# A change to a kernel

A Trainium2 kernel in Tile for eight cores. Each change is traced through the code before it is run; then its result is given, and at the end why.

## The inputs

From the reference program:

~~~python
kernel_name = 'mk_prb_d2_jaxref_r4_7aa8d6'
~~~

The reference program's inputs, by name, type and shape, before any split over the cores:

~~~text
L0_attn_x: bfloat16 [2, 2048, 256]
L0_attn_w_qkv: bfloat16 [256, 768]
L0_attn_w_out: bfloat16 [256, 256]
L0_ffn_w1: bfloat16 [1024, 256]
L0_ffn_b1: bfloat16 [1024]
L0_ffn_w2: bfloat16 [256, 1024]
L0_ffn_b2: bfloat16 [256]
L1_attn_time_mix_k: bfloat16 [256]
L1_attn_time_mix_v: bfloat16 [256]
L1_attn_time_mix_r: bfloat16 [256]
L1_attn_W_k: bfloat16 [256, 256]
L1_attn_W_v: bfloat16 [256, 256]
L1_attn_W_r: bfloat16 [256, 256]
L1_attn_W_o: bfloat16 [256, 256]
L1_attn_time_decay: bfloat16 [256]
L1_attn_time_first: bfloat16 [256]
L1_ffn_router: bfloat16 [256, 8]
L1_ffn_experts_gate: bfloat16 [8, 256, 128]
L1_ffn_experts_up: bfloat16 [8, 256, 128]
L1_ffn_experts_down: bfloat16 [8, 128, 256]
L1_ffn_shared_gate: bfloat16 [256, 256]
L1_ffn_shared_up: bfloat16 [256, 256]
L1_ffn_shared_down: bfloat16 [256, 256]
~~~

## The kernel

This version passes the check below.

~~~python
import numpy as np
import ml_dtypes
import concourse.bass as bass
import concourse.tile as tile
from concourse import mybir
F32 = mybir.dt.float32
BF = mybir.dt.bfloat16
I32 = mybir.dt.int32
ALU = mybir.AluOpType
ACTF = mybir.ActivationFunctionType
P = 128
NCH = 4
CH = 512
BLK = 128
HB = BLK + 1
SL = 130
GROUPS = [list(range(8))]
NEG = -1.0e30
def input_shard_spec():
    return {"L0_attn_x": ("core_a", None, None)}
def _tables():
    T, D = 2048, 16
    inv = 1.0 / (10000.0 ** (np.arange(0, D, 2, dtype=np.float32) / np.float32(D)))
    fr = np.outer(np.arange(T, dtype=np.float32), inv.astype(np.float32)).astype(np.float32)
    cos, sin = np.cos(fr).T, np.sin(fr).T
    c16 = np.repeat(cos, 2, axis=0)
    s16 = np.repeat(sin, 2, axis=0).copy()
    s16[0::2] *= -1.0
    tq = np.tile(np.concatenate([c16, s16], 0), (4, 1))
    tc_ = np.tile(c16, (8, 1))
    ts_ = np.tile(s16, (8, 1))
    return [np.ascontiguousarray(a).astype(ml_dtypes.bfloat16) for a in (tq, tc_, ts_)]
def kernel(tc, ins, outs):
    nc = tc.nc
    out = outs[0]
    V, S, G, PE, SY = nc.vector, nc.scalar, nc.gpsimd, nc.tensor, nc.sync
    pid = nc.partition_id()
    grp = pid // 4
    j = pid % 4
    tq_d, tc_d, ts_d = [nc.inline_tensor(a, name=n) for a, n in zip(_tables(), ("ropeq", "ropec", "ropes"))]
    ident_np = np.eye(P, dtype=np.float32).astype(ml_dtypes.bfloat16)
    tri_np = np.triu(np.ones((P, P), np.float32)).astype(ml_dtypes.bfloat16)
    cst_d = nc.inline_tensor(np.concatenate([ident_np, tri_np, np.ones((P, P), ml_dtypes.bfloat16) * ml_dtypes.bfloat16(1.0 / 256)], 1), name="cst")
    hm_np = np.ones((8, P, 4), np.float32)
    hm_np[0, :, 0] = 0.0
    hm_np[4, :, 0] = 0.0
    hm_d = nc.inline_tensor(hm_np, name="hmask")
    x = ins["L0_attn_x"][0]
    from contextlib import ExitStack
    ctx = ExitStack()
    with ctx:
        cp = ctx.enter_context(tc.sbuf_pool(name="const", bufs=1))
        wk = ctx.enter_context(tc.sbuf_pool(name="work", bufs=2))
        pp = ctx.enter_context(tc.sbuf_pool(name="probs", bufs=5))
        ps_s = ctx.enter_context(tc.psum_pool(name="ps_s", bufs=2))
        ps_pv = ctx.enter_context(tc.psum_pool(name="ps_pv", bufs=1))
        ps_mm = ctx.enter_context(tc.psum_pool(name="ps_mm", bufs=3))
        def mm_tile():
            return ps_mm.tile([P, 512], F32, name="mm")
        def tr_tile():
            t = ps_mm.tile([P, 1024], BF, name="trp", tag="mm")
            return t
        ET = mybir.EngineType
        ctx.enter_context(tc.manual_schedule(engines={ET.PE, ET.Activation, ET.DVE, ET.Pool, ET.SP}))
        def after(inst, dep):
            tc.add_manual_dep(inst.ins if hasattr(inst, "ins") else inst, (dep.ins if hasattr(dep, "ins") else dep).name,
                              mybir.DependencyInfo(mybir.DependencyClass.Sync, mybir.DependencyReason.DATA), reason="order")
        xo = cp.tile([P, 4, 256], BF, name="xo")
        for c in range(4):
            (SY if c == 0 else G).dma_start(out=xo[:, c, :], in_=x[bass.ds(j * BLK + CH * c, BLK), :])
        cst = cp.tile([P, 3 * P], BF, name="cst")
        SY.dma_start(out=cst[:], in_=cst_d[:, :])
        ident, tri, onesm = cst[:, 0:P], cst[:, P:2 * P], cst[:, 2 * P:3 * P]
        wqkv = ins["L0_attn_w_qkv"]
        wraw = cp.tile([P, 2, 3, 64], BF, name="wraw")
        for s in range(3):
            S.dma_start(out=wraw[:, :, s, :], in_=wqkv.rearrange("(k p) c -> p k c", p=P)[:, :, bass.ds(j * 64 + 256 * s, 64)])
        tq = cp.tile([P, 2048], BF, name="tq")
        tcos = cp.tile([P, 2048], BF, name="tcos")
        tsin = cp.tile([P, 2048], BF, name="tsin")
        def rope_load(c):
            for d, t in ((tq_d, tq), (tc_d, tcos), (ts_d, tsin)):
                SY.dma_start(out=t[:, CH * c:CH * (c + 1)], in_=d[:, CH * c:CH * (c + 1)])
        rope_load(0)
        w1n = cp.tile([P, 8, 256], BF, name="w1n")
        def mid_loads(dep):
            after(SY.dma_start(out=w1n[:], in_=ins["L0_ffn_w1"].rearrange("(n p) d -> p n d", p=P)), dep)
            rope_load(1)
        w2n = cp.tile([P, 2, 1024], BF, name="w2n")
        xh = cp.tile([4, 256], BF, name="xh")
        hm = cp.tile([P, 4], F32, name="hm")
        vecb = cp.tile([P, 24], BF, name="vecb")
        vec = cp.tile([P, 24], F32, name="vec")
        wn = cp.tile([P, 4, 2, 256], BF, name="wn")
        wout = cp.tile([P, 4, 256], BF, name="wout")
        gate = cp.tile([P, 2, 8, P], BF, name="gate")
        up = cp.tile([P, 2, 8, P], BF, name="up")
        down = cp.tile([P, 8, 256], BF, name="down")
        sgu = cp.tile([P, 2, 2, 256], BF, name="sgu")
        sdown = cp.tile([P, 2, 256], BF, name="sdown")
        rout = cp.tile([P, 2, 8], BF, name="rout")
        rout32 = cp.tile([P, 2, 8], F32, name="rout32")
        b1, b2 = vec[:, 0:8], vec[:, 8:10]
        mixv = [vec[:, 10 + 2 * i:12 + 2 * i] for i in range(3)]
        wdec, ufirst = vec[:, 16:18], vec[:, 18:20]
        def late_loads(dep):
            after(SY.dma_start(out=w2n[:], in_=ins["L0_ffn_w2"].rearrange("(n p) d -> p n d", p=P)), dep)
            rope_load(2)
            for i, n in enumerate(("W_k", "W_v", "W_r", "W_o")):
                SY.dma_start(out=wn[:, i, :, :], in_=ins["L1_attn_" + n].rearrange("(n p) d -> p n d", p=P))
            SY.dma_start(out=vecb[:, 0:8], in_=ins["L0_ffn_b1"].rearrange("(n p) -> p n", p=P))
            for i, n in enumerate(("L0_ffn_b2", "L1_attn_time_mix_k", "L1_attn_time_mix_v", "L1_attn_time_mix_r",
                                   "L1_attn_time_decay", "L1_attn_time_first")):
                SY.dma_start(out=vecb[:, 8 + 2 * i:10 + 2 * i], in_=ins[n].rearrange("(n p) -> p n", p=P))
            for hh in range(4):
                SY.dma_start(out=wout[32 * hh:32 * hh + 16, :, :],
                             in_=ins["L0_attn_w_out"].rearrange("(g r) c -> r g c", r=64)[16 * hh:16 * hh + 16, :, :])
            rope_load(3)
            SY.dma_start(out=xh[0:1, :], in_=x[bass.ds((j * BLK + 2047) % 2048, 1), :])
            for c in range(1, 4):
                SY.dma_start(out=xh[c:c + 1, :], in_=x[bass.ds(j * BLK + (CH * c - 1), 1), :])
            SY.dma_start(out=hm[:], in_=hm_d[bass.ds(pid, 1), :, :].rearrange("a p f -> (a p) f"))
            SY.dma_start(out=rout[:], in_=ins["L1_ffn_router"].rearrange("(k p) e -> p k e", p=P))
            for t, n in ((gate, "experts_gate"), (up, "experts_up")):
                for k in range(2):
                    SY.dma_start(out=t[:, k, :, :], in_=ins["L1_ffn_" + n][:, k * P:(k + 1) * P, :].rearrange("e p d -> p e d"))
            SY.dma_start(out=down[:], in_=ins["L1_ffn_experts_down"].rearrange("e p d -> p e d"))
            for i, n in enumerate(("shared_gate", "shared_up")):
                SY.dma_start(out=sgu[:, i, :, :], in_=ins["L1_ffn_" + n].rearrange("(k p) d -> p k d", p=P))
            SY.dma_start(out=sdown[:], in_=ins["L1_ffn_shared_down"].rearrange("(k p) d -> p k d", p=P))
        def rsqrt(vin, shape, pool, nm):
            hv = pool.tile(shape, F32, name=nm + "hv")
            ti = pool.tile(shape, I32, name=nm + "ti")
            y = pool.tile(shape, F32, name=nm + "y")
            a = pool.tile(shape, F32, name=nm + "a")
            V.tensor_scalar(hv[:], vin, 1.0, 1e-5, op0=ALU.mult, op1=ALU.add)
            V.tensor_scalar(ti[:], hv[:].bitcast(I32), 1, None, op0=ALU.logical_shift_right)
            V.tensor_scalar(y[:].bitcast(I32), ti[:], -1.0, float(0x5F3759DF), op0=ALU.mult, op1=ALU.add)
            V.tensor_scalar(hv[:], hv[:], -0.5, None, op0=ALU.mult)
            for _ in range(2):
                V.tensor_tensor(a[:], y[:], y[:], op=ALU.mult)
                V.tensor_tensor(a[:], a[:], hv[:], op=ALU.mult)
                V.scalar_tensor_tensor(y[:], a[:], 1.5, y[:], op0=ALU.add, op1=ALU.mult)
            return y
        wqk = cp.tile([P, 2, 3, 4, 32], BF, name="wqk")
        def wqk_prep():
            for k in range(2):
                q4 = wraw[:, k, 0, :].rearrange("p (h d) -> p h d", d=16)
                k4 = wraw[:, k, 1, :].rearrange("p (h d) -> p h d", d=16)
                for dst, lo, src, sw in ((0, 0, q4, 0), (0, 16, q4, 1), (1, 0, k4, 0), (1, 16, k4, 0), (2, 0, k4, 1), (2, 16, k4, 1)):
                    o = wqk[:, k, dst, :, lo:lo + 16]
                    if sw:
                        G.tensor_copy(o[:, :, 0:16:2], src[:, :, 1:16:2])
                        V.tensor_copy(o[:, :, 1:16:2], src[:, :, 0:16:2])
                    else:
                        (V if lo == 0 else G).tensor_copy(o, src)
        qT = cp.tile([P, 2048], BF, name="qT")
        kT = cp.tile([P, 2048], BF, name="kT")
        vv = cp.tile([P, 16, 4, 32], BF, name="vv")
        xs = [cp.tile([P, 2, P], BF, name=f"xs{c}") for c in range(4)]
        xg = [cp.tile([P, 8, 2, P], BF, name=f"xg{c}") for c in range(4)]
        xlast = cp.tile([P, 40, 2], BF, name="xlast")
        eps = cp.tile([P, 1], F32, name="eps")
        V.memset(eps[:], 1e-5)
        def ownln(c0, c1, between=None):
            n_ = c1 - c0
            st = wk.tile([P, n_, 6], F32, name=f"st{c0}", bufs=1)
            mv = wk.tile([P, n_, 2], F32, name=f"mv{c0}", bufs=1)
            for n in range(n_):
                V.bn_stats(st[:, n, :], xo[:, c0 + n, :])
            for n in range(n_):
                V.bn_aggr(mv[:, n, :], st[:, n, :])
            rs = wk.tile([P, n_], F32, name=f"rs{c0}", bufs=1)
            S.activation(rs[:], mv[:, :, 1], ACTF.Sqrt, bias=eps[:])
            if between is not None:
                between()
            V.reciprocal(rs[:], rs[:])
            xn = wk.tile([P, n_, 256], BF, name=f"xn{c0}", bufs=1)
            for n in range(n_):
                V.tensor_scalar(xn[:, n, :], xo[:, c0 + n, :], mv[:, n, 0:1], rs[:, n:n + 1], op0=ALU.subtract, op1=ALU.mult)
            for n in range(n_):
                tp = tr_tile()
                for m in range(2):
                    PE.transpose(tp[:, m * P:(m + 1) * P], xn[:, n, m * P:(m + 1) * P], ident)
                last = S.copy(xs[c0 + n][:], tp[:, 0:256].rearrange("p (m t) -> p m t", m=2))
            return last
        def xgather(c):
            with tc.collective(replica_groups=GROUPS, shared_outs=[xg[c][:]], sems=1) as cc:
                (sem,) = cc.sems
                inc = cc.remote_dma_broadcast_einops(xg[c][:], xs[c][:], remote_sem=sem, repeat="R p k t -> S p R k t")
                cc.wait_inc(sem, inc, acquire=[xg[c][:]])
        def xlast_copy(c):
            return G.tensor_copy(xlast[:, 8 + 8 * c:16 + 8 * c, :], xg[c][:, :, :, P - 1])
        def prep(c):
            tcols = slice(CH * c, CH * (c + 1))
            def xr(k):
                return xg[c][:, bass.ds(grp * 4, 4), k, :]
            def proj(w):
                pt = mm_tile()
                for k in range(2):
                    PE.matmul(pt[:], lhsT=wqk[:, k, w, :, :].rearrange("p h d -> p (h d)"), rhs=xr(k), start=(k == 0), stop=(k == 1))
                return pt
            V.tensor_tensor(qT[:, tcols], proj(0)[:], tq[:, tcols], op=ALU.mult)
            yield 0
            ka = wk.tile([P, CH], BF, name="ka", bufs=1)
            V.tensor_tensor(ka[:], proj(1)[:], tcos[:, tcols], op=ALU.mult)
            yield 0
            kb = wk.tile([P, CH], BF, name="kb", bufs=1)
            V.tensor_tensor(kb[:], proj(2)[:], tsin[:, tcols], op=ALU.mult)
            V.tensor_tensor(kT[:, tcols], ka[:], kb[:], op=ALU.add)
            yield 0
            pv = mm_tile()
            for n in range(4):
                for k in range(2):
                    PE.matmul(pv[:, n * 64:(n + 1) * 64], lhsT=xg[c][:, bass.ds(grp * 4 + n, 1), k, :].rearrange("p a t -> p (a t)"), rhs=wraw[:, k, 2, :],
                              start=(k == 0), stop=(k == 1))
            V.tensor_copy(vv[:, 4 * c:4 * c + 4, :, 0:16], pv[:, 0:256].rearrange("p (n h d) -> p n h d", n=4, h=4))
            yield 0
        osend = [cp.tile([P, 8, SL], BF, name=f"osend{i}") for i in range(2)]
        ohalo = cp.tile([P, 1], BF, name="ohalo")
        V.memset(ohalo[:], 0.0)
        recvs = [cp.tile([P, 8, SL], BF, name=f"recv{i}") for i in range(3)]
        pvts = {}
        def qk(c, kb, hp):
            r = kb - 4 * c
            qs = 128 * r if r > 0 else 0
            n = 512 - qs
            sc = ps_s.tile([P, 2, 512], F32, name="sc")
            for h2 in range(2):
                h = 2 * hp + h2
                PE.matmul(sc[:, h2, 0:n], lhsT=kT[32 * h:32 * h + 32, kb * P:(kb + 1) * P],
                          rhs=qT[32 * h:32 * h + 32, CH * c + qs:CH * (c + 1)], start=True, stop=True)
            pr = pp.tile([P, 2, 512], BF, name="pr")
            S.activation(pr[:, :, 0:n], sc[:, :, 0:n], ACTF.Exp, scale=0.25)
            if r >= 0:
                G.affine_select(out=pr[:, :, 0:P], in_=pr[:, :, 0:P], pattern=[[0, 2], [1, P]], compare_op=ALU.is_ge,
                                fill=0.0, base=0, channel_multiplier=-1)
            return pr
        def pv_mm(c, kb, prs):
            r = kb - 4 * c
            qs = 128 * r if r > 0 else 0
            n = 512 - qs
            if kb == 0:
                pvts[c] = ps_pv.tile([P, 512], F32, name="pvt")
            pvt = pvts[c]
            for hp in range(2):
                for h2 in range(2):
                    h = 2 * hp + h2
                    PE.matmul(pvt[32 * h:32 * h + 32, qs:512], lhsT=vv[:, kb, h, :], rhs=prs[hp][:, h2, 0:n],
                              start=(kb == 0), stop=(kb == 4 * c + 3), skip_group_check=True)
        def norm(c):
            pvt = pvts[c]
            ot = wk.tile([P, 16, 32], F32, name="ot", bufs=1)
            V.transpose(ot[:].rearrange("p b r -> p (b r)"), pvt[:])
            rc = wk.tile([P, 16], F32, name="rc")
            V.reciprocal(rc[:], ot[:, :, 16])
            yield 0
            V.tensor_tensor(on[:, :, 0:16], ot[:, :, 0:16], rc[:].unsqueeze(2).to_broadcast([P, 16, 16]), op=ALU.mult)
            ob = wk.tile([P, 512], BF, name="ob", bufs=1)
            V.transpose(ob[:], on[:].rearrange("p b r -> p (b r)"))
            yield 0
            os_ = osend[c % 2]
            own = os_[:, bass.ds(grp * 4, 4), :]
            V.tensor_copy(own[:, :, 1:HB], ob[:].rearrange("p (s t) -> p s t", s=4))
            V.tensor_copy(own[:, 1:4, 0:1], ob[:].rearrange("p (s t) -> p s t", s=4)[:, 0:3, P - 1:P])
            V.tensor_copy(own[:, 0:1, 0:1], ohalo[:].unsqueeze(1))
            V.tensor_copy(ohalo[:], ob[:, 511:512])
            rv = recvs[c % 3]
            with tc.collective(replica_groups=GROUPS, shared_outs=[rv[:]], sems=1) as cc:
                (sem,) = cc.sems
                inc = cc.remote_dma_broadcast_einops(rv[:], os_[:], remote_sem=sem, rearrange="R p S t -> S p R t")
                cc.wait_inc(sem, inc, acquire=[rv[:]])
            yield 0
        w1T = cp.tile([P, 2, 1024], BF, name="w1T")
        w2T = cp.tile([P, 8, 256], BF, name="w2T")
        hg = wk.tile([P, 8, 2, 2 * HB], BF, name="hg", bufs=1)
        al1 = cp.tile([P, 8], F32, name="al1")
        wAB = cp.tile([P, 3, 2, 2, 256], BF, name="wAB")
        woT = cp.tile([P, 2, 256], BF, name="woT")
        woc = cp.tile([P, 4, 256], BF, name="woc")
        fb = cp.tile([P, 2, 4, HB], F32, name="fb")
        fbc = cp.tile([P, 2, 4, HB], F32, name="fbc")
        wdec_rep = cp.tile([P, 2, P], F32, name="wdec_rep")
        w128 = cp.tile([P, 2, 4], F32, name="w128")
        wcum = cp.tile([P, 2, P], F32, name="wcum")
        uwc = cp.tile([P, 8], F32, name="uwc")
        on = cp.tile([P, 16, 32], BF, name="on")
        al2 = cp.tile([P, 2], F32, name="al2")
        om = cp.tile([P, 6], F32, name="om")
        rsum = cp.tile([P, 4], F32, name="rsum")
        fbb = cp.tile([P, 2, 4, HB], BF, name="fbb")
        def memsets():
            G.memset(vv[:, :, :, 16:32], 1.0)
            G.memset(xlast[:, 0:8, :], 0.0)
            G.memset(on[:, :, 16:32], 0.0)
        def memsets2():
            for t in osend:
                G.memset(t[:], 0.0)
            G.memset(zz[:], 0.0)
            G.memset(wout[:], 0.0)
            G.memset(pcar[:], NEG)
            G.memset(qcar[:], 0.0)
            for i in range(2):
                G.memset(qls[i][:, :, 0:1], 0.0)
                G.memset(qas[i][:, :, 0:1], 1.0)
        sg1, sg2 = hg[:].rearrange("p m h t -> p (m h t)")[:, 0:2048].rearrange("p (n d) -> p n d", n=8), w2n
        def abs_mean(dst, src, n, step, size):
            for i in range(0, n, step):
                V.tensor_reduce(dst[:, i:i + step], src[:, i:i + step, :], axis=mybir.AxisListType.X, op=ALU.add, apply_absolute_value=True)
                yield 0
            G.tensor_scalar(dst[:], dst[:], 1.0 / size, None, op0=ALU.mult)
        def wprep():
            for m in range(2):
                tp = tr_tile()
                for n in range(8):
                    PE.transpose(tp[:, n * P:(n + 1) * P], sg1[:, n, m * P:(m + 1) * P], ident)
                V.tensor_copy(w1T[:, m, :], tp[:])
                yield 0
            yield from abs_mean(al2, w2n, 2, 1, 1024)
            S.activation(sg2[:], w2n[:], ACTF.Sign)
            yield 1.0
            for n in range(2):
                tp = tr_tile()
                for kk in range(8):
                    PE.transpose(tp[:, kk * P:(kk + 1) * P], sg2[:, n, kk * P:(kk + 1) * P], ident)
                V.tensor_copy(w2T[:, :, n * P:(n + 1) * P], tp[:].rearrange("p (k d) -> p k d", k=8))
                yield 0
        def wprep2():
            for i in range(4):
                tp = tr_tile()
                for m in range(2):
                    for n in range(2):
                        PE.transpose(tp[:, m * 256 + n * P:m * 256 + (n + 1) * P], wn[:, i, n, m * P:(m + 1) * P], ident)
                for m in range(2):
                    src = tp[:, m * 256:(m + 1) * 256]
                    if i == 3:
                        V.tensor_scalar(woT[:, m, :], src, 0.5 / (1.0 + 1e-9), None, op0=ALU.mult)
                    else:
                        V.tensor_scalar(wAB[:, i, 0, m, :], src, mixv[i][:, m:m + 1], None, op0=ALU.mult)
                        V.tensor_scalar(wAB[:, i, 1, m, :], src, om[:, 2 * i + m:2 * i + m + 1], None, op0=ALU.mult)
                yield 0
            for g in range(0, 4, 2):
                V.tensor_reduce(rsum[:, g:g + 2], wout[:, g:g + 2, :], axis=mybir.AxisListType.X, op=ALU.add)
                yield 0
            V.tensor_scalar(rsum[:], rsum[:], 1.0 / 256, None, op0=ALU.mult)
            for g in range(4):
                V.tensor_scalar(woc[:, g, :], wout[:, g, :], rsum[:, g:g + 1], None, op0=ALU.subtract)
            for m in range(2):
                V.tensor_tensor_scan(wcum[:, m, :], wdec_rep[:, m, :], zz[:], 0.0, op0=ALU.add, op1=ALU.add)
            yield 0
        def consts():
            for m in range(2):
                G.tensor_scalar(wdec_rep[:, m, :], zz[:], wdec[:, m:m + 1], None, op0=ALU.add)
            G.tensor_scalar(w128[:], wdec_rep[:, :, 0:4], 128.0, None, op0=ALU.mult)
            uw = wk.tile([P, 2], F32, name="uw", bufs=1)
            G.tensor_tensor(uw[:], wdec, ufirst, op=ALU.add)
            G.tensor_scalar(uwc[:, 0:2], uw[:], 30.0, None, op0=ALU.add)
            G.tensor_scalar(uwc[:, 2:4], uw[:], -30.0, None, op0=ALU.add)
            G.tensor_scalar(uwc[:, 4:6], uw[:], -0.5, None, op0=ALU.mult)
            G.tensor_scalar(uwc[:, 6:8], wdec, -1.0, None, op0=ALU.mult)
            G.tensor_scalar(om[:], vec[:, 10:16], -1.0, 1.0, op0=ALU.mult, op1=ALU.add)
            G.tensor_copy(rout32[:], rout[:])
            G.tensor_scalar(sdown[:], sdown[:], 0.5, None, op0=ALU.mult)
        def ffn_in():
            for c in range(4):
                G.tensor_copy(xno[:, :, c, 1:HB], xs[c][:])
                G.tensor_copy(xno[:, :, c, 0:1], xlast[:, bass.ds(grp * 4 + (j + 3) % 4 + (j + 3) // 4 * 8 + 8 * c, 1), :].rearrange("p a k -> p k a"))
            yield 0
            for m in range(2):
                tp = tr_tile()
                for c in range(4):
                    PE.transpose(tp[:, c * P:(c + 1) * P], xo[:, c, m * P:(m + 1) * P], ident)
                PE.transpose(tp[:, 512:516], xh[:, m * P:(m + 1) * P], ident[0:4, 0:4])
                V.tensor_scalar(xoT[:, m, :, 1:HB], tp[:, 0:512].rearrange("p (c t) -> p c t", c=4), b2[:, m:m + 1], None, op0=ALU.add)
                V.tensor_scalar(xoT[:, m, :, 0:1], tp[:, 512:516].unsqueeze(2), b2[:, m:m + 1], None, op0=ALU.add)
                yield 0
        xno = wk.tile([P, 2, 4, HB], BF, name="xno", bufs=1)
        xoT = wk.tile([P, 2, 4, HB], BF, name="xoT", bufs=1)
        def ffn_hidden(m):
            if True:
                ph = ps_s.tile([P, 2, 512], F32, name="sc")
                for half in range(2):
                    for k in range(2):
                        PE.matmul(ph[:, half, 0:2 * HB], lhsT=w1T[:, k, m * P:(m + 1) * P],
                                  rhs=xno[:, k, 2 * half:2 * half + 2, :].rearrange("p c t -> p (c t)"), start=(k == 0), stop=(k == 1))
                S.activation(hg[:, m, :, :], ph[:, :, 0:2 * HB], ACTF.Gelu, bias=b1[:, m:m + 1], scale=al1[:, m:m + 1])
        def ffn_out():
            for half in range(2):
                for n in range(2):
                    pf = mm_tile()
                    for k in range(8):
                        PE.matmul(pf[:, 0:2 * HB], lhsT=w2T[:, k, n * P:(n + 1) * P], rhs=hg[:, k, half, :], start=(k == 0), stop=(k == 7))
                    V.scalar_tensor_tensor(fb[:, n, 2 * half:2 * half + 2, :].rearrange("p c t -> p (c t)"), pf[:, 0:2 * HB], al2[:, n:n + 1],
                                           xoT[:, n, 2 * half:2 * half + 2, :].rearrange("p c t -> p (c t)"), op0=ALU.mult, op1=ALU.add)
                    V.tensor_copy(fbb[:, n, 2 * half:2 * half + 2, :].rearrange("p c t -> p (c t)"), fb[:, n, 2 * half:2 * half + 2, :].rearrange("p c t -> p (c t)"))
                    yield 0
                pm = mm_tile()
                for n in range(2):
                    PE.matmul(pm[:, 0:2 * HB], lhsT=onesm, rhs=fbb[:, n, 2 * half:2 * half + 2, :].rearrange("p c t -> p (c t)"), start=(n == 0), stop=(n == 1))
                for n in range(2):
                    V.tensor_tensor(fbc[:, n, 2 * half:2 * half + 2, :].rearrange("p c t -> p (c t)"),
                                    fb[:, n, 2 * half:2 * half + 2, :].rearrange("p c t -> p (c t)"), pm[:, 0:2 * HB], op=ALU.subtract)
                yield 0
        pcar = cp.tile([P, 2, 1], F32, name="pcar")
        qcar = cp.tile([P, 2, 1], F32, name="qcar")
        zz = cp.tile([P, P], F32, name="zz")
        qls = [cp.tile([P, 2, P + 1], F32, name=f"ql{i}") for i in range(2)]
        qas = [cp.tile([P, 2, P + 1], F32, name=f"qa{i}") for i in range(2)]
        def exchange(src, shape, nm):
            dst = wk.tile([P, 8] + shape, F32, name=nm)
            with tc.collective(replica_groups=GROUPS, shared_outs=[dst[:]], sems=1) as cc:
                (sem,) = cc.sems
                inc = cc.remote_dma_broadcast_einops(dst[:], src[:], remote_sem=sem, repeat="R p f -> S p R f")
                cc.wait_inc(sem, inc, acquire=[dst[:]])
            return dst
        def piece(c):
            rv = recvs[c % 3]
            tail = c == 3
            ql, qa = qls[c % 2], qas[c % 2]
            own = [rv[:, bass.ds(grp * 4 + r, 1), :].rearrange("p a t -> p (a t)") for r in range(4)]
            pa = mm_tile()
            for n in range(2):
                for r in range(4):
                    PE.matmul(pa[:, n * 256:n * 256 + HB], lhsT=woc[:, r, n * P:(n + 1) * P], rhs=own[r][:, 0:HB], start=(r == 0), stop=(r == 3))
            xc = wk.tile([P, 2, HB], F32, name="xc")
            V.tensor_tensor(xc[:], pa[:].rearrange("p (n t) -> p n t", n=2)[:, :, 0:HB], fbc[:, :, c, :], op=ALU.add)
            sq = wk.tile([P, 2, HB], BF, name="sq")
            V.tensor_tensor(sq[:], xc[:], xc[:], op=ALU.mult)
            yield 1.3
            pvr = mm_tile()
            for n in range(2):
                PE.matmul(pvr[:, 0:1], lhsT=sq[:, n, 1:HB], rhs=onesm[:, 0:1], start=(n == 0), stop=(n == 1))
            for n in range(2):
                PE.matmul(pvr[:, 1:2], lhsT=sq[:, n, 0:1].to_broadcast([P, P]), rhs=onesm[:, 0:1], start=(n == 0), stop=(n == 1))
            rs = rsqrt(pvr[:, 0:2], [P, 2], wk, "l1")
            rsh = wk.tile([P, 2], BF, name="rsh")
            V.tensor_copy(rsh[:, 0:1], rs[:, 0:1])
            V.tensor_tensor(rsh[:, 1:2], rs[:, 0:1], rsh[:, 0:1], op=ALU.subtract)
            yield 2.6
            prs = mm_tile()
            for i in range(2):
                PE.matmul(prs[:, 0:P], lhsT=rsh[:, i:i + 1].to_broadcast([P, P]), rhs=ident, start=(i == 0), stop=(i == 1))
            rsb = prs[:, 0:P].unsqueeze(1).to_broadcast([P, 2, P])
            xb = wk.tile([P, 2, HB], BF, name="xn1b")
            V.tensor_tensor(xb[:, :, 1:HB], xc[:, :, 1:HB], rsb, op=ALU.mult)
            if c == 0:
                V.tensor_scalar(xb[:, :, 0], xc[:, :, 0], rs[:, 1:2], hm[:, 0:1], op0=ALU.mult, op1=ALU.mult)
            else:
                V.tensor_scalar(xb[:, :, 0], xc[:, :, 0], rs[:, 1:2], None, op0=ALU.mult)
            xnf = wk.tile([P, 2, P], F32, name="xn1f")
            V.tensor_tensor(xnf[:], xc[:, :, 1:HB], rsb, op=ALU.mult)
            yield 1.3
            pkv = mm_tile()
            for i in range(3):
                if i == 2:
                    pr3 = mm_tile()
                for e in range(2):
                    o = pr3[:, e * P:(e + 1) * P] if i == 2 else pkv[:, (2 * i + e) * P:(2 * i + e + 1) * P]
                    first = True
                    for m in range(2):
                        for ab in range(2):
                            PE.matmul(o, lhsT=wAB[:, i, ab, m, e * P:(e + 1) * P],
                                      rhs=xb[:, m, (1 - ab):(1 - ab) + P], start=first, stop=(m == 1 and ab == 1))
                            first = False
                if i == 0:
                    yield 0
                if i == 1:
                    kv = wk.tile([P, 2, 2, P], F32, name="kv")
                    V.tensor_copy(kv[:].rearrange("p a e t -> p (a e t)"), pkv[:])
                    kk, v_ = kv[:, 0], kv[:, 1]
                    pl = wk.tile([P, 2, P + 1], F32, name="pl")
                    for m in range(2):
                        V.tensor_tensor_scan(pl[:, m, 1:], wdec_rep[:, m, :], kk[:, m, :], NEG, op0=ALU.add, op1=ALU.max)
                    pe_ = wk.tile([P, 2], F32, name="pend")
                    V.tensor_copy(pe_[:], pl[:, :, P])
                    pall = exchange(pe_, [2], "pall")
                    yield 0
            for m in range(2):
                PE.matmul(pr3[:, 256:264], lhsT=xnf[:, m, :], rhs=rout32[:, m, :], start=(m == 0), stop=(m == 1))
            rt = wk.tile([P, 2, P], F32, name="rt")
            S.activation(rt[:], pr3[:, 0:256].rearrange("p (e t) -> p e t", e=2), ACTF.Tanh, scale=0.5)
            lg = wk.tile([P, 8], F32, name="lg")
            V.tensor_copy(lg[:], pr3[:, 256:264])
            kw = wk.tile([P, 2, P], F32, name="kw", bufs=1)
            for m in range(2):
                V.tensor_scalar(kw[:, m, :], kk[:, m, :], uwc[:, 6 + m:7 + m], None, op0=ALU.add)
            acts = wk.tile([P, 10, P], BF, name="acts")
            def gu(g, which):
                units = list(range(4 * g, min(4 * g + 4, 10)))
                pt = mm_tile()
                for ui, u in enumerate(units):
                    for k in range(2):
                        lt = (gate, up)[which][:, k, u, :] if u < 8 else sgu[:, which, k, (u - 8) * P:(u - 7) * P]
                        PE.matmul(pt[:, ui * P:(ui + 1) * P], lhsT=lt, rhs=xb[:, k, 1:HB], start=(k == 0), stop=(k == 1))
                return pt
            def gate_act(g, pg):
                w = 512 if g < 2 else 256
                th = wk.tile([P, 512], BF, name="th")
                S.activation(th[:, 0:w], pg[:, 0:w], ACTF.Tanh, scale=0.5)
                s1 = wk.tile([P, 512], BF, name="s1")
                V.scalar_tensor_tensor(s1[:, 0:w], th[:, 0:w], 1.0, pg[:, 0:w], op0=ALU.add, op1=ALU.mult)
                return s1
            def up_act(g, s1, pu):
                w = 512 if g < 2 else 256
                units = list(range(4 * g, min(4 * g + 4, 10)))
                V.tensor_tensor(acts[:, units[0]:units[0] + len(units), :].rearrange("p e t -> p (e t)"), s1[:, 0:w], pu[:, 0:w], op=ALU.mult)
            yield 0
            t8 = wk.tile([P, 8], F32, name="t8")
            V.max(t8[:], lg[:])
            nm = wk.tile([P, 1], F32, name="nm")
            V.tensor_scalar(nm[:], t8[:, 0:1], -1.0, None, op0=ALU.mult)
            pg = gu(0, 0)
            yield 0.5
            ex = wk.tile([P, 8], F32, name="ex")
            sm = wk.tile([P, 1], F32, name="sm")
            S.activation(ex[:], lg[:], ACTF.Exp, bias=nm[:], accum_out=sm[:])
            s1 = gate_act(0, pg)
            pu = gu(0, 1)
            yield 0.5
            chain = wk.tile([P, 2, 5], F32, name="pchain")
            V.tensor_copy(chain[:, :, 0:1], pcar[:])
            for m in range(2):
                V.tensor_tensor_scan(chain[:, m, 1:5], w128[:, m, :], pall[:, bass.ds(grp * 4, 4), m], chain[:, m, 0:1], op0=ALU.add, op1=ALU.max)
            V.tensor_copy(pl[:, :, 0:1], chain[:, :, bass.ds(j, 1)])
            for m in range(2):
                V.scalar_tensor_tensor(pl[:, m, 1:P], wcum[:, m, 0:P - 1], pl[:, m, 0:1], pl[:, m, 1:P], op0=ALU.add, op1=ALU.max)
            d2 = wk.tile([P, 2, P], F32, name="d2", bufs=1)
            V.tensor_tensor(d2[:], pl[:, :, 0:P], kw[:], op=ALU.subtract)
            ee = wk.tile([P, 3, 2, P], F32, name="ee")
            V.tensor_scalar(ee[:, 0], d2[:], 0.0, -30.0, op0=ALU.min, op1=ALU.max)
            V.tensor_scalar(ee[:, 1], d2[:], 0.0, 30.0, op0=ALU.max, op1=ALU.min)
            sp, sn, th1 = ee[:, 0], ee[:, 1], ee[:, 2]
            for m in range(2):
                V.tensor_scalar(th1[:, m, :], d2[:, m, :], uwc[:, m:m + 1], uwc[:, 2 + m:3 + m], op0=ALU.min, op1=ALU.max)
            V.tensor_copy(pcar[:], chain[:, :, 4:5])
            yield 1.6
            S.activation(ee[:, 0], ee[:, 0], ACTF.Exp)
            S.activation(ee[:, 1], ee[:, 1], ACTF.Exp, scale=-1.0)
            for m in range(2):
                S.activation(th1[:, m, :], th1[:, m, :], ACTF.Tanh, scale=0.5, bias=uwc[:, 4 + m:5 + m])
            up_act(0, s1, pu)
            pg = gu(1, 0)
            yield 0.9
            snv = wk.tile([P, 2, P], F32, name="snv", bufs=1)
            V.tensor_tensor(snv[:], sn, v_, op=ALU.mult)
            for m in range(2):
                V.tensor_tensor_scan(ql[:, m, 1:], sp[:, m, :], snv[:, m, :], 0.0, op0=ALU.mult, op1=ALU.add)
                V.tensor_tensor_scan(qa[:, m, 1:], sp[:, m, :], zz[:], 1.0, op0=ALU.mult, op1=ALU.add)
            qe = wk.tile([P, 4], F32, name="qe")
            V.tensor_copy(qe[:, 0:2], qa[:, :, P])
            V.tensor_copy(qe[:, 2:4], ql[:, :, P])
            qall = exchange(qe, [4], "qall")
            yield 0
            s1 = gate_act(1, pg)
            pu = gu(1, 1)
            yield 0
            gg = wk.tile([P, 2, P], F32, name="gg")
            V.tensor_tensor(gg[:], ql[:, :, 0:P], v_, op=ALU.subtract)
            V.scalar_tensor_tensor(gg[:], th1, 1.0, gg[:], op0=ALU.add, op1=ALU.mult)
            V.scalar_tensor_tensor(gg[:], gg[:], 0.5, v_, op0=ALU.mult, op1=ALU.add)
            V.scalar_tensor_tensor(gg[:], rt[:], 1.0, gg[:], op0=ALU.add, op1=ALU.mult)
            up_act(1, s1, pu)
            pg = gu(2, 0)
            yield 0
            V.reciprocal(sm[:], sm[:])
            cf = wk.tile([P, 8], F32, name="cf")
            V.scalar_tensor_tensor(cf[:], lg[:], t8[:, 1:2], ex[:], op0=ALU.is_ge, op1=ALU.mult)
            cfb = wk.tile([P, 8], BF, name="cfb")
            V.tensor_scalar(cfb[:], cf[:], sm[:], 0.5, op0=ALU.mult, op1=ALU.mult)
            hh = wk.tile([P, 2, P], F32, name="hh")
            V.scalar_tensor_tensor(hh[:], th1, 1.0, qa[:, :, 0:P], op0=ALU.add, op1=ALU.mult)
            V.scalar_tensor_tensor(hh[:], rt[:], 1.0, hh[:], op0=ALU.add, op1=ALU.mult)
            s1 = gate_act(2, pg)
            pu = gu(2, 1)
            yield 0.6
            cB = wk.tile([P, 8, P], BF, name="cB")
            for hf in range(2):
                pc = mm_tile()
                for e4 in range(4):
                    e = hf * 4 + e4
                    PE.matmul(pc[:, e4 * P:(e4 + 1) * P], lhsT=cfb[:, e:e + 1].to_broadcast([P, P]), rhs=ident, start=True, stop=True)
                (S.copy if tail else V.tensor_copy)(cB[:, 4 * hf:4 * hf + 4, :].rearrange("p e t -> p (e t)"), pc[:])
                (V if tail else G).tensor_tensor(acts[:, 4 * hf:4 * hf + 4, :], acts[:, 4 * hf:4 * hf + 4, :], cB[:, 4 * hf:4 * hf + 4, :], op=ALU.mult)
                if hf == 0:
                    up_act(2, s1, pu)
                yield 0
            qch = wk.tile([P, 2, 5], F32, name="qch")
            V.tensor_copy(qch[:, :, 0:1], qcar[:])
            for m in range(2):
                V.tensor_tensor_scan(qch[:, m, 1:5], qall[:, bass.ds(grp * 4, 4), m], qall[:, bass.ds(grp * 4, 4), 2 + m], qch[:, m, 0:1],
                                     op0=ALU.mult, op1=ALU.add)
            qi = wk.tile([P, 2, 1], F32, name="qi")
            V.tensor_scalar(qi[:], qch[:, :, bass.ds(j, 1)], 0.5, None, op0=ALU.mult)
            y = wk.tile([P, 2, P], BF, name="y")
            for m in range(2):
                V.scalar_tensor_tensor(y[:, m, :], hh[:, m, :], qi[:, m, :], gg[:, m, :], op0=ALU.mult, op1=ALU.add)
            V.tensor_copy(qcar[:], qch[:, :, 4:5])
            yield 0
            po = mm_tile()
            for r in range(4):
                PE.matmul(po[:, 0:256], lhsT=own[r][:, 1:HB], rhs=wout[:, r, :], start=(r == 0), stop=False, skip_group_check=True)
            for k in range(2):
                PE.matmul(po[:, k * P:(k + 1) * P], lhsT=fbb[:, k, c, 1:HB], rhs=ident, start=False, stop=False, skip_group_check=True)
            yield 0
            for e in range(8):
                PE.matmul(po[:, 0:256], lhsT=acts[:, e, :], rhs=down[:, e, :], start=False, stop=False, skip_group_check=True)
                if e == 3:
                    yield 0
            yield 0
            for k in range(2):
                PE.matmul(po[:, 0:256], lhsT=acts[:, 8 + k, :], rhs=sdown[:, k, :], start=False, stop=False, skip_group_check=True)
            for k in range(2):
                PE.matmul(po[:, 0:256], lhsT=y[:, k, :], rhs=woT[:, k, :], start=False, stop=(k == 1), skip_group_check=True)
            fo = wk.tile([P, 256], BF, name="fo")
            V.tensor_copy(fo[:], po[:, 0:256])
            fall = wk.tile([P, 8, 256], BF, name="fall", bufs=1)
            with tc.collective(replica_groups=GROUPS, shared_outs=[fall[:]], sems=1) as cc:
                (sem,) = cc.sems
                inc = cc.remote_dma_broadcast_einops(fall[:], fo[:], remote_sem=sem, repeat="R p f -> S p R f")
                cc.wait_inc(sem, inc, acquire=[fall[:]])
            for b in range(2):
                SY.dma_start(out=out[b, CH * c:CH * (c + 1), :].rearrange("(r p) f -> p r f", p=P), in_=fall[:, 4 * b:4 * b + 4, :])
            yield 0
        def run(*gens):
            for g in gens:
                for _ in g:
                    pass
        wz = cp.tile([P, 512], BF, name="wz")
        V.memset(wz[:], 0.0)
        pwz = ps_pv.tile([P, 512], F32, name="pvt")
        def warm(n):
            for _ in range(n):
                PE.matmul(pwz[:], lhsT=wz[:, 0:P], rhs=wz[:], start=True, stop=True, skip_group_check=True)
        memsets()
        warm(8)
        dep0 = ownln(0, 1)
        mid_loads(dep0)
        xgather(0)
        warm(9)
        ownln(1, 4, wqk_prep)
        for c in range(1, 4):
            xgather(c)
        memsets2()
        S.activation(sg1, w1n[:], ACTF.Sign)
        run(prep(0))
        HALF = 1.0
        LAG = 4
        clock = [0.0]
        active = []
        class Filler:
            def __init__(self, gen, lead=None):
                self.gen, self.lead, self.at, self.n, self.done = gen, lead, clock[0], 0, False
            def ready(self):
                if self.at > clock[0] + 1e-6:
                    return False
                if self.n == 0 and getattr(self, "after", None) is not None:
                    if not self.after.done:
                        return False
                    self.after, self.at = None, clock[0] + 3.0
                    return False
                return self.lead is None or self.lead.done or (self.lead.n >= self.n + LAG and not getattr(self, "wait_all", False))
            def step(self):
                try:
                    d = next(self.gen)
                    self.at = clock[0] + HALF + d
                    self.n += 1
                except StopIteration:
                    self.done = True
                    active.remove(self)
        def add(gen, lead=None, front=False):
            f = Filler(gen, lead)
            active.insert(0, f) if front else active.append(f)
            return f
        def pump(n=1):
            got = 0
            while got < n:
                for f in active:
                    if f.ready():
                        f.step()
                        if not f.done:
                            got += 1
                        break
                else:
                    return got
            return got
        def drain(fillers):
            for f in fillers:
                while not f.done:
                    f.step()
        def dummy(n=1):
            for _ in range(n):
                pt = mm_tile()
                PE.matmul(pt[:], lhsT=wz[:, 0:P], rhs=wz[:], start=True, stop=True, skip_group_check=True)
        def start1():
            for c in range(4):
                dep = xlast_copy(c)
            late_loads(dep)
        prev = None
        pcs = []
        for c in range(4):
            if c == 0:
                must = [add(prep(1)), add(abs_mean(al1, w1n, 8, 4, 256))]
            elif c == 1:
                G.tensor_copy(vec[:, 0:20], vecb[:, 0:20])
                must = [add(prep(2)), add(wprep()), add(ffn_in())]
                w2 = add(wprep2())
            elif c == 2:
                must = [add(prep(3))]
                for m in range(8):
                    ffn_hidden(m)
                    clock[0] += HALF
                    pump(1)
                fo_ = add(ffn_out())
                drain([w2])
                pcs.append(add(piece(0), fo_))
                pcs[0].lead, pcs[0].wait_all = fo_, True
            else:
                must = []
            for kb in range(4 * c + 4):
                if (c, kb) == (0, 2):
                    start1()
                prs = [qk(c, kb, 0)]
                clock[0] += HALF
                if not pump(1):
                    dummy(1)
                prs.append(qk(c, kb, 1))
                if prev is not None:
                    pv_mm(*prev)
                    if prev[0] != c:
                        nf = add(norm(c - 1), front=True)
                        nf.step()
                        if c == 1:
                            consts()
                        if c >= 2:
                            pcs.append(add(piece(c - 1), pcs[-1]))
                            pcs[-1].after = nf
                prev = (c, kb, prs)
                clock[0] += HALF
                if not pump(2):
                    dummy(1)
            drain(must)
        pv_mm(*prev)
        run(norm(3))
        pcs.append(add(piece(3), pcs[-1]))
        while active:
            clock[0] += HALF
            pump(2)
~~~

## The check

Each version is built for the chip and then run in the instruction-level simulator with its race detector on. The run must end, and the outputs must be finite and agree with the reference within bounds. A version can fail by a data race, a semaphore race, a deadlock, NaN or inf, wrong values, a read of memory that it has not written, or a refusal by the build. The simulator fills memory that was never written with NaN and refuses most reads of bytes that still belong to an earlier tile. Tile gives a tile its slot at its first write; tiles of one tag take their slots in the order in which the code first writes them, while other ready work may be reordered; a deadlock over slots is found when the kernel is built.

## Change 1, to the kernel above

~~~diff
--- before.py
+++ after.py
@@ -371,8 +371,8 @@
                 for c in range(4):
                     PE.transpose(tp[:, c * P:(c + 1) * P], xo[:, c, m * P:(m + 1) * P], ident)
                 PE.transpose(tp[:, 512:516], xh[:, m * P:(m + 1) * P], ident[0:4, 0:4])
-                V.tensor_scalar(xoT[:, m, :, 1:HB], tp[:, 0:512].rearrange("p (c t) -> p c t", c=4), b2[:, m:m + 1], None, op0=ALU.add)
-                V.tensor_scalar(xoT[:, m, :, 0:1], tp[:, 512:516].unsqueeze(2), b2[:, m:m + 1], None, op0=ALU.add)
+                V.tensor_copy(xoT[:, m, :, 1:HB], tp[:, 0:512].rearrange("p (c t) -> p c t", c=4))
+                V.tensor_copy(xoT[:, m, :, 0:1], tp[:, 512:516].unsqueeze(2))
                 yield 0
         xno = wk.tile([P, 2, 4, HB], BF, name="xno", bufs=1)
         xoT = wk.tile([P, 2, 4, HB], BF, name="xoT", bufs=1)
@@ -392,14 +392,16 @@
                         PE.matmul(pf[:, 0:2 * HB], lhsT=w2T[:, k, n * P:(n + 1) * P], rhs=hg[:, k, half, :], start=(k == 0), stop=(k == 7))
                     V.scalar_tensor_tensor(fb[:, n, 2 * half:2 * half + 2, :].rearrange("p c t -> p (c t)"), pf[:, 0:2 * HB], al2[:, n:n + 1],
                                            xoT[:, n, 2 * half:2 * half + 2, :].rearrange("p c t -> p (c t)"), op0=ALU.mult, op1=ALU.add)
-                    V.tensor_copy(fbb[:, n, 2 * half:2 * half + 2, :].rearrange("p c t -> p (c t)"), fb[:, n, 2 * half:2 * half + 2, :].rearrange("p c t -> p (c t)"))
+                    V.tensor_scalar(fbb[:, n, 2 * half:2 * half + 2, :].rearrange("p c t -> p (c t)"), fb[:, n, 2 * half:2 * half + 2, :].rearrange("p c t -> p (c t)"),
+                                    b2[:, n:n + 1], None, op0=ALU.add)
                     yield 0
                 pm = mm_tile()
                 for n in range(2):
                     PE.matmul(pm[:, 0:2 * HB], lhsT=onesm, rhs=fbb[:, n, 2 * half:2 * half + 2, :].rearrange("p c t -> p (c t)"), start=(n == 0), stop=(n == 1))
                 for n in range(2):
-                    V.tensor_tensor(fbc[:, n, 2 * half:2 * half + 2, :].rearrange("p c t -> p (c t)"),
-                                    fb[:, n, 2 * half:2 * half + 2, :].rearrange("p c t -> p (c t)"), pm[:, 0:2 * HB], op=ALU.subtract)
+                    V.scalar_tensor_tensor(fbc[:, n, 2 * half:2 * half + 2, :].rearrange("p c t -> p (c t)"),
+                                           fb[:, n, 2 * half:2 * half + 2, :].rearrange("p c t -> p (c t)"), b2[:, n:n + 1], pm[:, 0:2 * HB],
+                                           op0=ALU.add, op1=ALU.subtract)
                 yield 0
         pcar = cp.tile([P, 2, 1], F32, name="pcar")
         qcar = cp.tile([P, 2, 1], F32, name="qcar")
@@ -719,6 +721,8 @@
             for kb in range(4 * c + 4):
                 if (c, kb) == (0, 2):
                     start1()
+                if (c, kb) == (1, 6):
+                    consts()
                 prs = [qk(c, kb, 0)]
                 clock[0] += HALF
                 if not pump(1):
@@ -729,8 +733,6 @@
                     if prev[0] != c:
                         nf = add(norm(c - 1), front=True)
                         nf.step()
-                        if c == 1:
-                            consts()
                         if c >= 2:
                             pcs.append(add(piece(c - 1), pcs[-1]))
                             pcs[-1].after = nf
~~~

### Trace

1. The diff, in order.
 - `ffn_in`: two `tensor_scalar` adds of `b2` from the PSUM tile `tp` become `tensor_copy` into `xoT[:, m, :, 1:HB]` and `xoT[:, m, :, 0:1]`.
 - `ffn_out`: the `fbb` copy becomes a `tensor_scalar` that adds `b2[:, n:n + 1]`.
 - `ffn_out`: the `fbc` subtraction becomes a `scalar_tensor_tensor`, `(fb + b2) - pm`.
 - Main loop: `consts()` is now called at `(c, kb) == (1, 6)`, before `qk`.
 - Main loop: the call `if c == 1: consts()` after `nf.step()` (c=1, kb=0) is removed. The call writes `wdec_rep`, `w128`, `uw`, `uwc`, `om`, `rout32` and `sdown` on GpSimd. No tag, PSUM bank or semaphore is added.

2. `ffn_in`. Shapes are as before: `tp[:, 0:512]` viewed as [P, 4, 128] into [P, 4, 128], and `tp[:, 512:516].unsqueeze(2)` as [P, 4, 1] into [P, 4, 1]. VectorE may read PSUM at bf16, and the output is bf16 in SBUF. `xoT` then holds x without the bias; its only reader is the `fb` line of `ffn_out`.

3. `ffn_out` values. Is the bias lost or counted twice? `fb = pf * al2 + xoT` now lacks `b2`. `fbb = fb + b2` restores it, and `onesm` (1/256) averages `fbb` into `pm`. `fbc = (fb + b2) - pm` is the centred value of the same quantity as before. `fb` has no other reader; `piece` reads `fbc` in `xc` and `fbb` in the `po` matmuls. The bias appears exactly once in each, and only the rounding point moves.

4. Operands of the new `fbc` line. `fb[:, n, 2 * half:2 * half + 2, :]` flattened is [P, 258] fp32, `b2[:, n:n + 1]` is [P, 1] fp32 in SBUF, and `pm[:, 0:2 * HB]` is [P, 258] in PSUM. The Trainium skill's PSUM page allows a VectorE instruction one tensor input from PSUM; here that is `pm` alone. `b2` is `vec[:, 8:10]`, written by `G.tensor_copy(vec[:, 0:20], vecb[:, 0:20])` at the top of c=1, while `ffn_out` is added at c=2. The operands are legal and written.

5. The moved `consts()`. Which readers of its outputs might be traced before c=1, kb=6? `wprep2` reads `om` in `V.tensor_scalar(wAB[:, i, 1, m, :], src, om[:, 2 * i + m:2 * i + m + 1], ...)` for i = 0, 1, 2, and `wdec_rep` in its scan. `piece` reads `w128`, `uwc`, `rout32` and `sdown`, but the first piece is added at c=2. `wprep2` is added at c=1 with no lead and no `after`, so only the pump decides when it runs. The pump has to be run by hand.

6. c=0. The clock starts at 0, each kb adds 2, and `active` is [prep(1), abs_mean].
 - kb0: clock 1, prep step 1; clock 2, prep step 2 and abs_mean step 1.
 - kb1: clock 3, prep step 3; clock 4, prep step 4 and abs_mean step 2.
 - kb2: clock 5, both finish. A finishing step adds nothing to `got`, so a dummy follows.
 The list is then empty, and the clock is 8 after kb3. `prev` is (0, 3, ...).

7. c=1, clock 8. `active` is [P2 = prep(2), W = wprep, F = ffn_in, W2 = wprep2], each with `at` 8. Yields: P2 four; W seven, the fifth being `yield 1.0`; F three; W2 seven.
 - kb0: clock 9, P2 step 1. After `pv_mm`, norm(0) is put in front and stepped once (`at` 10). This is where `consts()` used to be. Clock 10, `pump(2)`: norm step 2, P2 step 2.
 - kb1: clock 11, norm step 3. Clock 12: norm finishes without counting, P2 step 3, W step 1 (`at` 13).
 - kb2: clock 13, P2 step 4. Clock 14: P2 finishes, W step 2 (`at` 15), F step 1 (`at` 15).
 - kb3: clock 15, W step 3. Clock 16: W step 4 (`at` 17), F step 2 (`at` 17).
 - kb4: clock 17, W step 5. It traces the Sign activation and yields 1.0, so `at` = 17 + 1 + 1 = 19. Clock 18, `pump(2)`: W is not ready (19 > 18), F step 3 counts one, F is then at 19, and W2 with `at` 8 is ready. W2 takes step 1.

8. Is anything able to hold W2 back there? `ready()` tests `at`, then `after` when `n == 0` (never set on `w2`), then `self.lead is None`, which is true. Step 1 is therefore traced at c=1, kb=4, two trips before `consts()`.

9. What W2 step 1 reads. It transposes `wn[:, 0]`, writes `wAB[:, 0, 0, ...]` with `mixv[0]` (in `vec`, written), and then reads `om[:, 0:1]` and `om[:, 1:2]`. The only write of `om` is in `consts`: `G.tensor_scalar(om[:], vec[:, 10:16], -1.0, 1.0, ...)`. No memset covers it; `memsets` and `memsets2` do not name `om`. Dependencies follow the traced order, so the later write can only be ordered after this read, not before it. The read is of a tile that nothing has written.

10. The following trips.
 - kb5: clock 19, W step 6. Clock 20: W step 7, F finishes, W2 step 2, which reads `om[:, 2:4]`, also unwritten.
 - kb6: `consts()` is traced first, so i = 2 and the `wdec_rep` scan (step 7) come after the writes.
 The first two of the three mix weights take unwritten factors.

11. Remaining places. `sdown`, `rout32` and `uwc` are first read in `piece(0)` during or after c=2, well after kb=6 of c=1. `zz`, `vec` and `rout` are available to `consts` at the later point, since `memsets2` and `late_loads` are traced in the prologue and at c=0, kb=2, and the copy of `vecb` into `vec` at the top of c=1. The move breaks only `om`.

12. Weighing. The bias rearrangement is algebraically sound and legal. The moved `consts()` leaves `om` unwritten when `wprep2` reads it at c=1, kb=4. The filler clock is computed while the code is traced, so this happens on every schedule. NaN would follow through `wAB` into `pkv`, but the read itself comes first. The forecast is a read of memory that was never written.

Verdict before the run: it reads memory that it has not written, or goes out of bounds (chance of passing: 3 in 100).

### Result

The version read memory that it had not written, or went out of bounds.

~~~text
concourse.bass_interp.WorkerFailure: Worker process crashed during simulation: 1 (exit code 1), 2 (exit code 1), 3 (exit code 1), 4 (exit code 1), 5 (exit code 1), 6 (exit code 1), 7 (exit code 1), 8 (exit code 1)
Worker 1 raised RuntimeError: Attempt to read data for sbuf tensor om_190 (id: 62) accessed memory that's uninitialized
(The other workers' errors are in this exception's `raised`, and on stderr.)
~~~

## Trying a fix

Steps 7 to 10 already find it. Worker 1's `om_190` is the tile `om`, whose only write is in `consts()`, and the trigger `(1, 6)` comes after the first two `wprep2` steps. A repair can trace `consts()` before kb 4's closing `pump(2)`; `(1, 4)` does so and keeps it deferred.

~~~diff
--- before.py
+++ after.py
@@ -722,5 +722,5 @@
                 if (c, kb) == (0, 2):
                     start1()
-                if (c, kb) == (1, 6):
+                if (c, kb) == (1, 4):
                     consts()
                 prs = [qk(c, kb, 0)]
~~~

At kb 4 the write of `om` is traced before both pumps of that trip, so all six reads of `om` and the `wdec_rep` scan follow their writes. The call neither advances the filler clock nor takes a PSUM tile, so the pump order stays. `vec`, `rout`, `sdown` and `zz` are written by then. What remains is a second fault hidden by the first, perhaps in the bias rearrangement, whose algebra and operands hold; that risk is small. Chance of passing: 93 in 100.

The patched version passed the check.

The pass confirms that the call at `(1, 4)` comes early enough and that the rearranged bias agrees within the bounds; the patched version was not run on a chip. The patch cures the fault. It gives up two of the six trips of deferral and leaves the order to the filler clock, so a changed `yield` could bring the fault back. The head of `wprep2`, ahead of its loop over `i`, is another place to mend.

## Why change 1 failed

The deciding rule comes from the code and the check: the first write must be traced before the first read, because dependencies are taken from traced accesses. Before the change, `consts()` ran at c=1, kb=0, before any step of `wprep2`, and that alone protected these reads.

A chip would be harmed too (not run): `wAB[:, 0, 1]` and `wAB[:, 1, 1]`, the second halves of the k and v weights, would be scaled by stale SBUF bytes.

The trace in hindsight. The forecast was right. Step 7 decided it, running the filler clock to kb=4, with step 8 excluding any hold on `wprep2` and step 9 finding the single writer of `om`. The failing result settles that the checker meets `om` itself first, as step 12 ranked it, but it did not test the values in steps 2 to 4. The patched version keeps the moved bias and passed, which bears those steps out.

To carry over. When a setup call moves within code whose order a trace-time scheduler picks, step that scheduler by hand up to the first reader of each buffer the call writes, since a generator without a lead may run before the new call site.
